# A change to a kernel

A Trainium2 kernel in raw Bass. Each change is traced through the code before it is run; then its result is given, and at the end why.

## The inputs

The reference program's inputs, by name, type and shape:

~~~text
x: float32 [3125, 256]
src: int32 [100000]
dst: int32 [100000]
edge_attr_128: float32 [100000, 128]
edge_weight: float32 [100000]
edge_weight_n2: float32 [100000]
L0_gnn_W1: float32 [256, 256]
L0_gnn_W2: float32 [256, 256]
L1_gnn_Wn: float32 [256, 256]
L1_gnn_bn: float32 [256]
L1_gnn_We: float32 [256, 128]
L1_gnn_be: float32 [256]
L1_gnn_attn: float32 [1, 1, 256]
L2_gnn_gamma: float32 [256]
L2_gnn_beta: float32 [256]
L2_gnn_W_in: float32 [256, 256]
L2_gnn_b_in: float32 [256]
L2_gnn_W_out: float32 [256, 256]
L2_gnn_b_out: float32 [256]
L2_gnn_W_x2i: float32 [512, 512]
L2_gnn_b_x2i: float32 [512]
L2_gnn_W_h2h: float32 [256, 512]
L3_gnn_W_conv: float32 [256, 128]
L3_gnn_b_conv: float32 [128]
L3_gnn_W_lin: float32 [128, 64]
L3_gnn_b_lin: float32 [64]
L3_gnn_W_dec1: float32 [64, 128]
L3_gnn_b_dec1: float32 [128]
L3_gnn_W_dec2: float32 [128, 256]
L3_gnn_b_dec2: float32 [256]
~~~

## The kernel

This version passes the check below. Parts that the changes do not touch are left out, as marked.

~~~python
import concourse.bass as bass
from concourse import mybir
from contextlib import ExitStack
fp32 = mybir.dt.float32
bf16 = mybir.dt.bfloat16
i32 = mybir.dt.int32
ALU = mybir.AluOpType
ACT = mybir.ActivationFunctionType
AX = mybir.AxisListType
ds = bass.ds
N = 3125
E = 100000
D = 256
DE = 128
P = 125
NB = N // P
EC = E // P
L = 128
# ... lines 19 to 24 left out
S = 128
# ... lines 26 to 76 left out
    def sb(self, name, shape, dt=fp32):
        return self.ctx.enter_context(self.nc.sbuf_tensor(f"{self.tag}_{name}", shape, dt))
# ... lines 79 to 95 left out
def load_rows(sp, rows, sem):
    for tile, vector in rows:
# ... lines 98 to 162 left out
def phase_count(nc, k, src, dst, w_in, w_out, we, be, attn, A, B, X):
    ctx = ExitStack()
    with ctx:
# ... lines 166 to 190 left out
        chain_sem, pool_chain = a.sem("chain"), a.sem("pool_chain")
# ... lines 192 to 200 left out
        with nc.Block() as block:
            @block.sync
            def _(sp):
# ... lines 204 to 217 left out
                for t, (plane, rows) in enumerate(((k["dblk_rows"], dbr), (k["sblk_rows"], sbr))):
                    sp.wait_ge(rowed, t + 1)
                    sp.dma_start(plane, rows[:, :]).then_inc(stored, 16)
# ... lines 221 to 331 left out
            def _(act):
                for t, (rows, plane) in enumerate(((dbr, dblkg), (sbr, sblkg))):
                    act.wait_ge(split, t + 1)
                    nc.scalar.copy(rows[:, :].rearrange("g (j p) -> g j p", j=C), by_node(plane)).then_inc(rowed, 1)
# ... lines 336 to 384 left out
def phase_front(nc, k, edge_attr, A, X):
    ctx = ExitStack()
    with ctx:
# ... lines 388 to 426 left out
        rooted, listed, rowed, needed, begun_at, tabled, list_chain, tallied, shifted = (
            b.sem(n) for n in ("rooted", "listed", "rowed", "needed", "begun_at", "tabled", "list_chain", "tallied", "shifted"))
# ... lines 429 to 450 left out
        with nc.Block() as block:
# ... lines 452 to 495 left out
            def _(dve):
# ... lines 497 to 580 left out
                PER = 4 + 2 * 6
                with dve.Fori(1, TURNS - 1) as i:
                    chain = Chain(dve, dve_chain, PER * i + (start - PER))
                    turn(chain, i, False, False)
                    assert chain.n == PER, chain.n
                chain = Chain(dve, dve_chain, start + PER * (TURNS - 2))
# ... lines 587 to 653 left out
                dve.wait_ge(rooted, 1)
                v.reciprocal(k["dinv"][:, :], root[:, :]).then_inc(rooted, 1)
                dve.wait_ge(rooted, 2)
            @block.scalar
            def _(act):
# ... lines 659 to 663 left out
                def low(i, u):
# ... lines 665 to 680 left out
                def turn(i, first):
                    for u in range(4):
# ... lines 683 to 686 left out
                        low(i, u)
# ... lines 688 to 734 left out
                nc.scalar.activation(root[:, :], deg[:, :], ACT.Sqrt).then_inc(rooted, 1)
# ... lines 736 to 848 left out
def phase_logits(nc, k, logit, negated, scratch):
    ctx = ExitStack()
    with ctx:
# ... lines 852 to 856 left out
        least, low, floor, ones = s.sb("least", [L, 2]), s.sb("low", [1, 4]), s.sb("floor", [L, 1]), s.sb("ones", [P, L])
        greatest, diag = s.sb("greatest", [P, NB]), scratch[:, :, 0:P]
        BLOCKS, BANKS = NCW // L, 4
        WRITES = -(-BLOCKS // BANKS)
        rows = s.sb("rows", [L, BLOCKS, L], bf16)
# ... lines 862 to 873 left out
        with nc.Block() as block:
            @block.sync
            def _(sp):
# ... lines 877 to 882 left out
                for b in range(BLOCKS):
                    if b % BANKS == BANKS - 1 or b == BLOCKS - 1:
                        b0 = b // BANKS * BANKS
                        sp.wait_ge(copied, b + 1)
                        sp.dma_start(k["src_rows"][b0 * L:(b + 1) * L, :].rearrange("(b c) l -> c b l", c=L), rows[:, b0:b + 1, :]
# ... lines 888 to 917 left out
            def _(dve):
# ... lines 919 to 954 left out
                chain(v.tensor_reduce(low[:, 0:2], bank(7)[0:1, 0:2 * L].rearrange("p (t l) -> p t l", t=2), AX.X, ALU.min))
                chain(v.tensor_tensor(low[:, 2:3], low[:, 0:1], low[:, 1:2], ALU.add))
                v.scalar_tensor_tensor(low[:, 3:4], low[:, 2:3], 0.01, low[:, 2:3], ALU.mult, ALU.max).then_inc(bounded, 1)
# ... lines 958 to 1008 left out
            def _(act):
                for b in range(BLOCKS):
                    act.wait_ge(flipped, b + 1)
                    nc.scalar.copy(rows[:, b, :], bank(b % BANKS)[:, 0:L]).then_inc(copied, 1)
# ... lines 1013 to 1027 left out
            def _(pe):
# ... lines 1029 to 1039 left out
                t_.matmul(bank(7)[:, 256:257], ones[0:1, :], low[:, 3:4], start=True, stop=True).then_inc(gathered, 1)
# ... lines 1041 to 1090 left out
class RowNorm:
    CHAINED = 5
    def __init__(self, s):
        self.stats, self.mv = s.sb("stats", [P, 2, 6]), s.sb("mv", [P, 2, 2])
        self.ve, self.sd, self.rs = s.sb("ve", [P, 2]), s.sb("sd", [P, 2]), s.sb("rs", [P, 2])
        self.shifted, self.rooted = Count(s, "shifted"), Count(s, "rooted")
        self.passed = s.sem("passed")
    def on_dve(self, nc, dve, chain, d, h, r, y):
        v = nc.vector
        chain(v.bn_stats(self.stats[:, h, :], r))
        dve.sem_inc(self.passed, 1)
        chain(v.bn_aggr(self.mv[:, h, :], self.stats[:, h, :]))
        chain(v.tensor_scalar(self.ve[:, h:h + 1], self.mv[:, h, 1:2], EPS, None, ALU.add))
        dve.sem_inc(self.shifted.sem, 1)
        self.rooted.after(dve, d)
        chain(v.reciprocal(self.rs[:, h:h + 1], self.sd[:, h:h + 1]))
        chain(v.tensor_scalar(y, r, self.mv[:, h, 0:1], self.rs[:, h:h + 1], ALU.subtract, ALU.mult))
    def on_act(self, nc, act, d, h):
        self.shifted.after(act, d)
        nc.scalar.activation(self.sd[:, h:h + 1], self.ve[:, h:h + 1], ACT.Sqrt).then_inc(self.rooted.sem, 1)
def phase_gemm(nc, k, tag, X, weights, width, rows, chained, epilogue, fetch=None):
    KC = D // 128
    ctx = ExitStack()
    with ctx:
# ... lines 1115 to 1117 left out
        tiles = {name: s.sb(name, [P, vec.shape[-1]]) for name, vec in rows.items()}
# ... lines 1119 to 1123 left out
        n_ready = 16 * (len(weights) + len(rows))
        with nc.Block() as block:
            @block.sync
            def _(sp):
                for wd, c0, n in weights:
                    sp.dma_start(w[:, :, c0:c0 + n], wd.rearrange("(t c) n -> c t n", c=128)).then_inc(ready, 16)
                load_rows(sp, [(tiles[name], vec) for name, vec in rows.items()], ready)
# ... lines 1131 to 1182 left out
class Linear:
    KC = D // 128
    def __init__(self, nc, s, k, x, rowed, weights, rows, chained, finish):
# ... lines 1186 to 1188 left out
        self.rows = {name: (s.sb(name, [P, vec.shape[-1]]), vec) for name, vec in rows.items()}
        self.tiles = {name: tile for name, (tile, _) in self.rows.items()}
        self.pt, self.po = s.ps("pt", [128, 2, 512]), s.ps("pl", [128, 2, 512])
        self.ready, self.chain_sem = s.sem("ready"), s.sem("lchain")
        self.n_ready = 16 * (1 + len(rows))
        self.turned, self.copied, self.multiplied, self.finished = (
            Count(s, n, 2) for n in ("turned", "copied", "multiplied", "finished"))
    def load(self, sp):
        sp.dma_start(self.w[:, :, :], self.weights.rearrange("(t c) n -> c t n", c=128)).then_inc(self.ready, 16)
        load_rows(sp, self.rows.values(), self.ready)
# ... lines 1199 to 1218 left out
    def act(self, act, d, h, n):
        self.turned.after(act, d)
        self.multiplied.freed(act, d)
        self.nc.scalar.copy(self.xt[:, h, :, :], self.pt[:, h, 0:self.KC * 128].rearrange("p (t q) -> p t q", q=128)[:, :, 0:P]
                            ).then_inc(self.copied.sem, 1)
# ... lines 1224 to 1227 left out
        chain = Chain(dve, self.chain_sem, d * self.chained)
# ... lines 1229 to 1232 left out
    def pool(self, pool):
        pass
# ... lines 1235 to 1308 left out
SET, SLOTS = 4, 9
def phase_decode(nc, k, H, X, scratch, a, out):
    ctx = ExitStack()
    with ctx:
# ... lines 1313 to 1323 left out
        stats, mv = s.sb("stats", [P, SET, 6]), s.sb("mv", [P, SET, 2])
        ve, sd, rs = s.sb("ve", [P, SET]), s.sb("sd", [P, SET]), s.sb("rs", [P, SET])
# ... lines 1326 to 1332 left out
        shifted, rooted, normed = (s.sem(n) for n in ("shifted", "rooted", "normed"))
# ... lines 1334 to 1336 left out
        with nc.Block() as block:
# ... lines 1338 to 1394 left out
            def _(act):
# ... lines 1396 to 1409 left out
                for i, group in enumerate(sets):
# ... lines 1411 to 1424 left out
                    nc.scalar.activation(sd[:, 0:len(group)], ve[:, 0:len(group)], ACT.Sqrt).then_inc(rooted, 1)
            @block.vector
            def _(dve):
# ... lines 1428 to 1436 left out
                def final(i):
                    group, h = sets[i], i % 2
                    for m, d in enumerate(group):
# ... lines 1440 to 1444 left out
                        chain(v.bn_stats(stats[:, m, :], r[:, m, :]))
                        ins = v.bn_aggr(mv[:, m, :], stats[:, m, :])
                    chain(ins)
                    g = len(group)
                    if i > 0:
                        dve.wait_ge(rooted, i)
                    v.tensor_scalar(ve[:, 0:g], mv[:, 0:g, 1], EPS, None, ALU.add).then_inc(shifted, 1)
                    dve.wait_ge(rooted, i + 1)
                    chain(v.reciprocal(rs[:, 0:g], sd[:, 0:g]))
                    if i > 1:
                        dve.wait_ge(stored[h], 16 * (i // 2))
                    for m in range(g):
                        ins = v.tensor_scalar(y[:, h, m, :], r[:, m, :], mv[:, m, 0:1], rs[:, m:m + 1], ALU.subtract, ALU.mult)
# ... lines 1458 to 1475 left out
def phase_weighted(nc, k, tag, by_dst, H, width, weight, make, attention=None, scratch=None):
    ctx = ExitStack()
    with ctx:
# ... lines 1479 to 1513 left out
        with nc.Block() as block:
# ... lines 1515 to 1563 left out
            def _(act):
# ... lines 1565 to 1573 left out
                def take(d):
                    act.wait_ge(summed, d + 1)
                    nc.scalar.copy(hooks["rows"](act, d), product(0)).then_inc(read, 1)
# ... lines 1577 to 1579 left out
                    if n == 2 and by_dst:
                        take(d - 2)
                    with act.Fori(g0 + 1, g1) as g:
                        widen(g)
                    tiles_full(act, g1)
                    tiles_free(act, d, n)
                    nc.scalar.copy(T[h][:, 0:half, :], tiles_of(ps)[:, 0:half, 0:P]).then_inc(moved, 1)
                    if n == 2 and by_dst:
                        hooks["act"](act, d - 2)
                left_ready.begin(act)
                if attention:
                    right_ready.begin(act)
                blocks(act, step)
                act.drain().then_inc(left_ready.sem(PARTS - 1), RING)
                if by_dst:
                    for d in (NB - 2, NB - 1):
                        take(d)
                        hooks["act"](act, d)
            @block.vector
            def _(dve):
                v = nc.vector
                def add(d):
                    for r in range(pairs):
                        out = hooks["sum"][:, 2 * r:min(2 * r + 2, NB), :].rearrange("p b n -> p (b n)")
                        multiplied.after(dve, d, r)
                        v.tensor_tensor(out, out, product(r, out.shape[-1]), ALU.add).then_inc(added.sem(r), 1)
                def measure(g):
                    dve.wait_ge(ring.arrived, g + 1)
                    v.tensor_scalar(far[:, ds(g % 2, 1), :].rearrange("p a n -> p (a n)"), ring.part(g, rf), -1.0, BIG,
                                    ALU.add, ALU.mult).then_inc(measured, 1)
                def attend(d, g):
                    powered.freed(dve, g, PARTS - 1)
                    measure(g + 1)
                    dve.wait_ge(measured, g + 2)
                    for f in range(PARTS):
                        right_ready.freed(dve, g, f)
                        for c in range(W):
                            q = W * f + c
                            ins = v.scalar_tensor_tensor(power[:, f, c, :], negated[:, ds(d, 1), :].rearrange("p a n -> p (a n)"),
                                                         logit[:, ds(G * g + q, 1)],
                                                         far[:, ds(g % 2, 1), q * S:q * S + P].rearrange("p a n -> p (a n)"),
                                                         ALU.add, ALU.min)
                        ins.then_inc(powered.sem(f), 1)
                def step(d, h, n):
                    g0, g1 = group_range(dve, k, d)
                    with dve.Fori(g0, g1) as g:
                        attend(d, g)
                    tiles_full(dve, g1)
                    tiles_free(dve, d, n)
                    if by_dst:
                        v.tensor_copy(T[h][:, half:NB, :], tiles_of(ps)[:, half:NB, 0:P]).then_inc(moved, 1)
                        if n == 2:
                            hooks["dve"](dve, d - 2)
                        return
                    v.tensor_copy(T[h][:, NB - 1, :], tiles_of(ps)[:, NB - 1, 0:P]).then_inc(last_moved, 1)
                    v.tensor_copy(T[h][:, half:NB - 1, :], tiles_of(ps)[:, half:NB - 1, 0:P]).then_inc(moved, 1)
                    if n > 0:
                        if n == 2:
                            for f in range(2):
                                added.freed(dve, d - 1, f)
                        add(d - 1)
                hooks["start"](dve)
                if attention:
                    powered.begin(dve)
                    dve.sem_inc(measured, 1)
                    measure(0)
                else:
                    right_ready.begin(dve)
                blocks(dve, step)
                dve.drain().then_inc(rights_read, RING)
                if by_dst:
                    for d in (NB - 2, NB - 1):
                        hooks["dve"](dve, d)
                else:
                    for f in range(2):
                        added.freed(dve, NB - 1, f)
                    add(NB - 1)
                    hooks["done"](dve)
            @block.gpsimd
            def _(pool):
# ... lines 1660 to 1678 stand in the diff
            chain(v.reciprocal(den, den))
            chain(v.tensor_scalar(r, sums[:, 0:D], den, 0.0, ALU.mult, ALU.max))
            chain(v.tensor_tensor(r, r, row(X, d), ALU.add))
            chain(v.bn_stats(stats, r))
            dve.sem_inc(passed, 1)
# ... lines 1684 to 1695 stand in the diff
    with ctx:
        s = Scope(nc, ctx, tag)
        sets = [range(d, min(d + SET, NB)) for d in range(0, NB, SET)]
        WIDE = PB * P
        HELD = 8
        T = s.sb("T", [L, HELD, SET * WIDE])
        po = s.ps("po", [128, 2, 2, 512])
        landed = [s.sem(f"landed{f}") for f in range(HELD)]
        used, moved = s.sem("used"), s.sem("moved")
        more = s.sem("more")
        def piece(n, group):
            w = len(group) * WIDE
            return (T[:, n % HELD, 0:w].rearrange("p (d n) -> p d n", n=WIDE) if by_dst else
                    T[:, n % HELD, 0:w].rearrange("p (d n) -> p d n", d=PB))
        with nc.Block() as block:
            @block.sync
            def _(sp):
                for i, group in enumerate(sets):
                    for q in range(PIECES):
                        n = PIECES * i + q
                        if n >= HELD:
                            sp.wait_ge(used, n - HELD + 1)
                        if by_dst:
                            tiles = k["pair"][group[0]:group[-1] + 1, 0, :, q * WIDE:(q + 1) * WIDE]
                        else:
                            tiles = k["pair"][PB * q:PB * q + PB, 1, :, group[0] * P:(group[-1] + 1) * P]
                        sp.dma_start(piece(n, group), tiles.rearrange("d p n -> p d n")).then_inc(landed[n % HELD], 16)
                    if i == 1 and load_more:
                        sp.wait_ge(more, load_more(sp, more))
            @block.tensor
            def _(pe):
                for i, group in enumerate(sets):
                    w = len(group) * P
                    if i >= 2:
                        pe.wait_ge(moved, 2 * (i - 1))
                    for q in range(PIECES):
                        n = PIECES * i + q
                        pe.wait_ge(landed[n % HELD], 16 * (n // HELD) + 16)
                        for t in range(PB):
                            b = PB * q + t
                            tiles = piece(n, group)[0:P, :, t * P:t * P + P] if by_dst else piece(n, group)[0:P, t, :]
                            for h in range(2):
                                ins = nc.tensor.matmul(po[:, i % 2, h, 0:w], H[:, b, 128 * h:128 * h + 128], tiles,
                                                       start=(b == 0), stop=(b == NB - 1))
                        ins.then_inc(used, 1)
            @block.scalar
            def _(act):
                for i, group in enumerate(sets):
                    act.wait_ge(used, PIECES * (i + 1))
                    for h in range(2):
                        nc.scalar.copy(out[:, h, group[0] * P:(group[-1] + 1) * P], po[:, i % 2, h, 0:len(group) * P]).then_inc(moved, 1)
        clear_semaphores(nc, s)
def phase_attention(nc, k, H, X, scratch):
    with ExitStack() as ctx:
        s = Scope(nc, ctx, "soft")
        logit = k["words"][:, :, 1]
        negated = s.sb("negated", [L, NB, P])
        phase_logits(nc, k, logit, negated[:, :, :], scratch)
        phase_attended(nc, k, H, X, scratch, (logit, negated))
def phase_batch_norm(nc, k, X, Hn, Q, gamma, beta):
    PART = NB // 5
    ctx = ExitStack()
    with ctx:
        s = Scope(nc, ctx, "bn")
        mean, scale, root = s.sb("mean", [P, D]), s.sb("scale", [P, D]), s.sb("root", [P, D])
        gm, bt = s.sb("gm", [P, D]), s.sb("bt", [P, D])
        pm, pv = s.ps("pm", [P, D]), s.ps("pv", [P, D])
        loaded, meaned, centred, squared, varied, shifted, rooted, chain_sem, done, stored = (
            s.sem(n) for n in ("loaded", "meaned", "centred", "squared", "varied", "shifted", "rooted", "chain", "done", "stored"))
        parts = [slice(PART * f, PART * f + PART) for f in range(5)]
        with nc.Block() as block:
            @block.sync
            def _(sp):
                load_rows(sp, [(gm, gamma), (bt, beta)], loaded)
                for f, part in enumerate(parts):
                    sp.wait_ge(done, f + 1)
                    for rows_of in EVEN:
                        sp.dma_start(k["cat"][part, rows_of, :].rearrange("b p n -> p b n"), Hn[rows_of, part, 0:D]
                                     ).then_inc(stored, 16)
                sp.wait_ge(stored, 16 * 10)
            @block.tensor
            def _(pe):
# ... lines 1778 to 1784 left out
                ins.then_inc(varied, 1)
            @block.scalar
            def _(act):
# ... lines 1788 to 1791 left out
                nc.scalar.activation(root[:, :], scale[:, :], ACT.Sqrt).then_inc(rooted, 1)
            @block.vector
            def _(dve):
# ... lines 1795 to 1802 left out
                dve.wait_ge(varied, 1)
                v.tensor_scalar(scale[:, :], pv[:, :], 1.0 / N, EPS, ALU.mult, ALU.add).then_inc(shifted, 1)
                dve.wait_ge(rooted, 1)
                chain(v.reciprocal(scale[:, :], root[:, :]))
# ... lines 1807 to 1811 left out
def phase_gates(nc, k, X, a_in, a_out, Hn, w_x2i, b_x2i, w_h2h, w_conv, out):
    KC = D // 128
    ctx = ExitStack()
    with ctx:
# ... lines 1816 to 1821 left out
        stats, mv = s.sb("stats", [P, NB, 6]), s.sb("mv", [P, NB, 2])
        ve, sd, rs = s.sb("ve", [P, NB]), s.sb("sd", [P, NB]), s.sb("rs", [P, NB])
# ... lines 1824 to 1828 left out
        varied, rooted, normed, y_turned, y_copied, y_multiplied, y_scaled = (
            s.sem(n) for n in ("varied", "rooted", "normed", "y_turned", "y_copied", "y_multiplied", "y_scaled"))
        with nc.Block() as block:
# ... lines 1832 to 1891 left out
            def _(act):
# ... lines 1893 to 1907 left out
                act.wait_ge(varied, 1)
                nc.scalar.activation(sd[:, :], ve[:, :], ACT.Sqrt).then_inc(rooted, 1)
# ... lines 1910 to 1916 left out
            def _(dve):
# ... lines 1918 to 1924 left out
                def update(d):
# ... lines 1926 to 1932 left out
                    chain(v.bn_stats(stats[:, d, :], X[:, d, :]))
# ... lines 1934 to 1939 left out
                for d in range(NB):
                    ins = v.bn_aggr(mv[:, d, :], stats[:, d, :])
                chain(ins)
                v.tensor_scalar(ve[:, :], mv[:, :, 1], EPS, None, ALU.add).then_inc(varied, 1)
                dve.wait_ge(rooted, 1)
                chain(v.reciprocal(rs[:, :], sd[:, :]))
                def norm(d):
                    v.tensor_scalar(X[:, d, :], X[:, d, :], mv[:, d, 0:1], rs[:, d:d + 1], ALU.subtract, ALU.mult).then_inc(normed, 1)
# ... lines 1948 to 2070 left out
~~~

## The check

Each version is built for the chip and then run in the instruction-level simulator with its race detector on. The run must end, and the outputs must be finite and agree with the reference within bounds. A version can fail by a data race, a semaphore race, a deadlock, NaN or inf, wrong values, a read of memory that it has not written, or a refusal by the build. The simulator fills memory that was never written with NaN and refuses most reads of bytes that still belong to an earlier tile.

## Change 1, to the kernel above

~~~diff
--- before.py
+++ after.py
@@ -1660,19 +1660,22 @@
                 hooks["pool"](pool)
         clear_semaphores(nc, s)
 def phase_attended(nc, k, H, X, scratch, attention):
-    PER = 9
+    PER = 8
     def make(s):
-        b = {n: s.sb(n, [P, w]) for n, w in (("den", 1), ("stats", 6), ("mv", 2), ("ve", 1), ("sd", 1), ("rs", 1), ("r", D))}
+        b = {n: s.sb(n, [P, w]) for n, w in (("den", 1), ("stats", 6), ("mv", 2), ("ve", 1), ("low", 1), ("rs", 1), ("r", D))}
         sums = s.sb("sums", [P, D + 1])
         varied, rooted, chain_sem, passed, finished = (s.sem(n) for n in ("varied", "rooted", "chain", "passed", "finished"))
         def rows(act, d):
             return sums[:, :]
-        def act(act, d):
-            act.wait_ge(varied, d + 1)
-            nc.scalar.activation(b["sd"][:, :], b["ve"][:, :], ACT.Sqrt).then_inc(rooted, 1)
+        def pool(pool):
+            nc.gpsimd.memset(b["low"][:, :], -0.5).then_inc(rooted, 1)
+            pool.wait_ge(rooted, 1)
+            for d in range(NB):
+                pool.wait_ge(varied, d + 1)
+                nc.gpsimd.tensor_tensor(b["rs"][:, :], b["ve"][:, :], b["low"][:, :], ALU.pow).then_inc(rooted, 1)
         def dve(dve, d):
             v = nc.vector
-            den, stats, mv, ve, sd, rs, r = (b[n][:, :] for n in ("den", "stats", "mv", "ve", "sd", "rs", "r"))
+            den, stats, mv, ve, rs, r = (b[n][:, :] for n in ("den", "stats", "mv", "ve", "rs", "r"))
             chain = Chain(dve, chain_sem, d * PER)
             dve.wait_ge(s.read, d + 1)
             chain(v.tensor_scalar(den, sums[:, D:D + 1], 1e-16, None, ALU.add))
@@ -1684,12 +1687,11 @@
             chain(v.bn_aggr(mv, stats))
             chain(v.tensor_scalar(ve, mv[:, 1:2], EPS, None, ALU.add))
             dve.sem_inc(varied, 1)
-            dve.wait_ge(rooted, d + 1)
-            chain(v.reciprocal(rs, sd))
+            dve.wait_ge(rooted, d + 2)
             chain(v.tensor_scalar(row(X, d), r, mv[:, 0:1], rs, ALU.subtract, ALU.mult))
             assert chain.n == PER, chain.n
             dve.sem_inc(finished, 1)
-        return {"pool": lambda pool: None, "rows": rows, "act": act, "dve": dve, "start": lambda dve: None}
+        return {"pool": pool, "rows": rows, "act": lambda act, d: None, "dve": dve, "start": lambda dve: None}
     phase_weighted(nc, k, "att", True, H, D + 1, None, make, attention, scratch)
 def phase_stream(nc, k, tag, H, by_dst, out, load_more=None):
     ctx = ExitStack()
~~~

### Trace

1. The diff, hunk by hunk.
   - `PER = 9` becomes `PER = 8`. This is the chain count per block in `phase_attended`.
   - In the buffer table `sd` [P, 1] goes and `low` [P, 1] comes, so the size is unchanged.
   - The hook `act(act, d)`, with its `act.wait_ge(varied, d + 1)` and its Sqrt, is removed.
   - A hook `pool(pool)` is added. It runs a memset of `low` to -0.5, a wait on `rooted`, then NB pow instructions from `ve` and `low` into `rs`, each raising `rooted`.
   - In `dve`, the wait on `rooted` goes from d + 1 to d + 2, and the reciprocal of `sd` goes.
   - The returned dictionary maps "pool" to the new function and "act" to a lambda that emits nothing.

2. Does the chain count still match `assert chain.n == PER`? The chained calls are: den add (1), reciprocal of den (2), `r` from sums (3), add of row X (4), `bn_stats` (5), `bn_aggr` (6), `ve` (7), final `tensor_scalar` (8). `chain(v.reciprocal(rs, sd))` was the eighth of nine. The total is 8, and the base `d * PER` follows it. Closed.

3. Do the `rooted` counts work? The memset brings `rooted` to 1 and the pool waits for 1. For d = 0 the pool waits `varied` ≥ 1, the pow brings `rooted` to 2, and Vector waits for 0 + 2. For d = 12 the pow brings it to 14 and the wait is 14. For d = 24, the last of NB = 25, the pow brings it to 26 and the wait is 26. Only the pool raises `rooted`, and only Vector raises `varied`, so no different increment can meet either wait. `varied` for d + 1 comes after Vector has passed the wait for pow d, so two pows are never outstanding together. Closed for both deadlock and semaphore race.

4. Is the new pool work legal and initialised? The memset and `tensor_tensor` use [P, 1] fp32 SBUF operands, with no PSUM, which the Trainium skill forbids on GpSimd. `low` is written by the memset before the first pow, with a semaphore wait between. `ve` is written by the seventh chained instruction before `varied` rises. `rs` is written by the pow before the final `tensor_scalar`. The Trainium skill does not say whether pow is offered for this engine's two-tensor form, so this stays a small residual risk. For values, (var + EPS) to the power -0.5 is the old reciprocal of the square root.

5. Can `ve` or `rs` be overwritten while still in use? Pow d + 1 writes `rs` after `varied` ≥ d + 2, which Vector raises in its next hook, after the chained final instruction of d. Vector rewrites `ve` for d + 1 only after it passed `rooted` ≥ d + 2, so pow d has read it. `Chain` itself is not printed, but the printed use puts `sem_inc` straight after a chained result. Closed.

6. Can the pool's place in its stream block anything? The body under `def _(pool):` is `hooks["pool"](pool)` alone, so no other pool work queues behind these waits. Vector supplies `varied` without needing anything from the pool except the previous pow. Closed.

7. What else did the removed block do? `act.wait_ge(varied, d + 1)` was the Scalar engine's only printed wait on the Vector hook. The Scalar engine also writes `sums`: `take(d)` is `act.wait_ge(summed, d + 1)` followed by `nc.scalar.copy(hooks["rows"](act, d), product(0)).then_inc(read, 1)`. `rows` returns `sums[:, :]`, a single buffer [P, D + 1], and waits for nothing. Vector waits `s.read` ≥ d + 1 and reads `sums[:, D:D + 1]` for den and then `sums[:, 0:D]` for `r`. Both precede `varied`.
   - Before: `hooks["act"](act, d)` stood between `take(d)` and `take(d + 1)`, so `varied` ≥ d + 1 protected the buffer.
   - After: does anything still hold `take(d + 1)` until Vector has read `sums` for d?

8. Candidate: `summed`. Test it on the tail, which is printed. The Scalar engine runs `take(23)`, an empty hook, `take(24)`, an empty hook. Vector, after `blocks(dve, step)` and its drain, runs `hooks["dve"]` for 23 and then 24. `take(24)` waits only `summed` ≥ 25. The body of PE that raises `summed` is left out.
   - Printed Vector increments that PE could use are `moved` and the attention counts. For block 24, `moved` comes from the `T` copy in `step`, issued before `hooks["dve"](dve, d - 2)`, which there is hook 22.
   - The drain's `rights_read` also precedes hook 23.
   - If PE waits on `read` before reusing `product(0)`, that count comes from `take(23)` on the Scalar engine, and it says nothing about Vector's reads.
   - So no printed increment made after Vector's reads of `sums` for 23 can feed `summed` = 25.

9. Candidates: `passed` and `finished`. Vector raises `passed` after `bn_stats`, which is after both `sums` reads, so a wait on it would have served. Both names are local to `make`, whose body is shown whole between the hunks, and no hook waits on either. They are not in the returned dictionary. `rooted` and `varied` are now waited on only by the pool and Vector. None of these holds the Scalar engine.

10. Candidate: the steady state. At step d the Scalar engine does `take(d - 2)`, widens, waits for tiles, copies half of `T`, and goes on to step d + 1, which holds `take(d - 1)`. Vector in step d copies its half of `T` and only then runs hook d - 2. For d = 2, as far as the printed lines show: the Scalar engine can finish its half of `T`, start step 3 and issue `take(1)` into `sums` once `summed` ≥ 2. Meanwhile Vector may be just starting hook 0, which reads `sums`. `tiles_full` for step 2 reflects Vector's attend work in step 2, which precedes hook 0. No printed Vector action after hook 0's reads stands before `take(1)`, so the hazard is there on each block and not only in the tail.

11. Could it show as another class first? The counts terminate, so no deadlock. `sums` is always written before `read` rises, so no unwritten bytes. If the overwrite landed early, block d would get block d + 1's sums, which would be wrong values, but the race detector objects to the unordered write itself. The Trainium skill's overview says the engines run in parallel and synchronise only through semaphores, so issue order on two queues does not close it.

12. Weighing. The pool chain, the chain count and the `rs`/`ve` reuse hold. The fault ranked first is the write of `sums` by `take(d + 1)` against Vector's reads of `sums` for block d, unordered since the wait on `varied` left the Scalar engine. It is structural, visible in the printed tail and repeated at every block. A refusal of pow by the build ranks behind it as mere uncertainty. The forecast is a data race on `sums`.

Verdict before the run: it fails with a data race (chance of passing: 5 in 100).

### Result

The version failed with a data race.

~~~text
RaceCondition: Single-core race (core 0)
WRITE(att_sums) without proper synchronization with prior op READ(att_sums) which is DVE instruction #8629, but this WRITE is only synchronized with DVE instructions through #8627.
Prior Instruction I-14918 : DVE TensorScalarPtr wait:S[att_read]>=R[DVE_tmp_14365] out=[dt.float32@att_den_set:[[1, 125], [1, 1]]] in=[dt.float32@att_sums_set+256:[[257, 125], [1, 1]], 0.0000000000000001] op0=AluOpType.add reverse0=False op1=AluOpType.bypass reverse1=False apply_transpose=False is_tensor_scalar_addr=False is_scalar_tensor_tensor=False is_tensor_tensor_scan=False negate_second_output=False  update:S[att_chain]++1
Current Instruction I-13614 : ACT TensorCopy wait:S[att_summed]>=24 out=[dt.float32@att_sums_set:[[257, 125], [1, 257]]] in=[dt.float32@att_ps_set+3584:[[4096, 125], [1, 257]]]  update:S[att_read]++1
~~~

## Trying a fix

Steps 7 and 10 found it: att_summed >= 24 is the wait of take(23), whose copy writes att_sums. The prior read, DVE #8629, is the den add of an earlier block, likely 22; Scalar is ordered only through #8627. The Scalar wait on varied must return, without the Sqrt.

~~~diff
--- before.py
+++ after.py
@@ -1692,5 +1692,5 @@
             assert chain.n == PER, chain.n
             dve.sem_inc(finished, 1)
-        return {"pool": pool, "rows": rows, "act": lambda act, d: None, "dve": dve, "start": lambda dve: None}
+        return {"pool": pool, "rows": rows, "act": lambda act, d: act.wait_ge(varied, d + 1), "dve": dve, "start": lambda dve: None}
     phase_weighted(nc, k, "att", True, H, D + 1, None, make, attention, scratch)
 def phase_stream(nc, k, tag, H, by_dst, out, load_more=None):
~~~

Vector raises varied for block d after both reads of sums, so the wait in the Scalar hook holds take(d + 1) behind them. The wait stands where the passing kernel had it, and Vector alone raises varied, so a second waiter adds no semaphore race. No buffer is added. What remains is the pow itself, in the build or in its values, and a fault that the first race hid. Chance of passing: 90 in 100.

The patched version passed the check.

The run confirms the pow, in the build and within the check's bounds, and the restored wait; the patched version was not run on a chip. It cures the fault and keeps the pow on the pool. "must return" is too strong: a Scalar wait on `passed` would also order the writes, since `passed` rises after both reads of `sums`. Beyond what the fault needs, the wait also holds the next `take` behind Vector's work from its last read of `sums` up to `ve`, as in the passing kernel. The block number 22 rests on left-out lines.

## Why change 1 failed

The deciding rule is from the Trainium skill's "Trainium Architecture — The Big Picture": engines synchronise only through semaphores, and unsynced access to the same memory is a real hazard. Before the change `act.wait_ge(varied, d + 1)` stood between `take(d)` and `take(d + 1)`, so it guarded `sums` as well as `ve`. A chip could therefore compute a block's result from the next block's sums (not run).

The trace in hindsight. The forecast of a data race on `sums` was right. Step 7 decided it, and it holds. Step 8 worked through `take(24)` against hook 23; the message names `take(23)`, likely against hook 22, one block earlier. Step 10's "the hazard is there on each block" rests on left-out lines, those of the Scalar engine's step ahead of `take(d - 2)`. Vector's attends of the following step come after the hook and might feed a wait there, so earlier blocks stay unproven. That the message names `take(23)`, which comes after the takes of all earlier blocks, speaks against the claim. Step 12 repeats it. The patched version passed with the pow in it, which settles step 4's doubt for the build and for the simulator's values.

To carry over. When work moves off an engine together with its wait, check whether that wait also kept the engine from overwriting a single buffer that another engine still reads. Here the data's own count, `summed`, did not replace it.
